# A change to a kernel

A Trainium2 kernel in raw Bass. Each change is traced through the code before it is run; then its result is given, and at the end why.

## The inputs

The reference program's inputs, by name, type and shape:

~~~text
x: float32 [2, 1024, 256]
ctx_1024: float32 [2, 77, 256]
fside_1x16xSxS2_0: float32 [1, 16, 1024, 77]
mask_Bx1x1xS2_ff0: float32 [2, 1, 1, 77]
L0_attn_Wq: float32 [256, 256]
L0_attn_Wk: float32 [256, 256]
L0_attn_Wv: float32 [256, 256]
L0_attn_Wff: float32 [256, 256]
L0_attn_bff: float32 [256]
L0_xattn_Wq: float32 [256, 1024]
L0_xattn_Wk: float32 [256, 1024]
L0_xattn_Wv: float32 [256, 1024]
L0_xattn_Wo: float32 [1024, 256]
L0_xattn_bo: float32 [256]
L0_ffn_ln_g: float32 [256]
L0_ffn_ln_b: float32 [256]
L0_ffn_attn_w: float32 [256, 256]
L0_ffn_attn_b: float32 [256]
L0_ffn_gate_w: float32 [256, 8]
L0_ffn_w1: float32 [8, 256, 1024]
L0_ffn_b1: float32 [8, 1024]
L0_ffn_w2: float32 [8, 1024, 256]
L0_ffn_b2: float32 [8, 256]
L0_ffn_next_w: float32 [256, 256]
L0_ffn_next_b: float32 [256]
L1_attn_adj_rows: int32 [32768]
L1_attn_adj_cols: int32 [32768]
L1_attn_adj_vals: float32 [32768]
L1_attn_wq: float32 [256, 64]
L1_attn_wk: float32 [256, 64]
L1_attn_wv_w: float32 [256, 256]
L1_attn_wv_b: float32 [256]
L1_attn_qkv_w: float32 [256, 1536]
L1_attn_out_w: float32 [512, 256]
L1_attn_out_b: float32 [256]
L1_attn_conv_w: float32 [8, 1, 33, 1]
L1_xattn_Wq: float32 [256, 1024]
L1_xattn_Wk: float32 [256, 1024]
L1_xattn_Wv: float32 [256, 1024]
L1_xattn_Wo: float32 [1024, 256]
L1_ffn_Wg: float32 [8, 256, 256]
L1_ffn_Wu: float32 [8, 256, 256]
L1_ffn_Wd: float32 [8, 256, 256]
L1_ffn_Wr: float32 [256, 8]
L1_ffn_temperature: float32 [1]
~~~

## The kernel

This version passes the check below. Parts that the changes do not touch are left out, as marked.

~~~python
from contextlib import ExitStack
import numpy as np
import concourse.bass as bass
from concourse import mybir
F32 = mybir.dt.float32
F32R = mybir.dt.float32r
BF16 = mybir.dt.bfloat16
I32 = mybir.dt.int32
ALU = mybir.AluOpType
ACT = mybir.ActivationFunctionType
AX = mybir.AxisListType.X
class Signal:
    def __init__(self, sem, raised=0):
        self.sem, self.raised, self.base, self.step = sem, raised, raised, 1
    def up(self):
        self.raised += self.step
        return self.sem, self.step
# ... lines 18 to 26 left out
    def wait_ge(self, signal, n):
        self.wait_value(signal, signal.base + n * signal.step)
# ... lines 29 to 32 left out
    def step(self, ins, signal=None):
# ... lines 34 to 39 left out
class Kernel:
# ... lines 41 to 76 left out
    def over(self, name, first, skip, shape, dt=F32R):
        return self.nc.alloc_sbuf_tensor_at(name, shape, dt, offset=self.places[first] + skip)
def mm(pe, o, l, r, first=True, last=True):
    return pe.e.matmul(o, l, r, start=first, stop=last, skip_group_check=True)
def tt(v, o, a, b, op):
    return v.e.tensor_tensor(o, a, b, op)
# ... lines 83 to 96 left out
    for job in jobs:
        n[job[0]] = out[job] = n.get(job[0], 0) + 1
    return out
class Edges:
    NB = 4
    LOTS = 64
    RING = 5
    def __init__(self, K, c):
        self.K = K
        nc, sb = K.nc, K.sb
        self.adj = nc.dram_tensor("adj", [1024 * 1024 + 128, 1], F32, kind="Internal").ap()
        self.kdram = nc.dram_tensor("adj_key", [256, 128], F32, kind="Internal").ap()
# ... lines 109 to 161 left out
        ins = ts(v, self.PL[:, 2:3], self.PL[:, 0:1], 64.0, None, ALU.is_lt, None)
# ... lines 163 to 167 left out
        ins = ts(v, self.PL[:, 2:3], self.PL[:, 2:3], 2.0 ** 100, None, ALU.mult, None)
# ... lines 169 to 186 left out
        ins = ts(v, self.GP[:, 1:2], self.PL[:, 0:1], -log4, 95 * log4, ALU.mult, ALU.add)
# ... lines 188 to 192 left out
    def edges_sp(self, sp):
        A = self.K.A
# ... lines 195 to 201 left out
    def load_sp(self, sp, i):
        src = self.kdram[self.NB * i:self.NB * i + self.NB, :].rearrange("a e -> (a e)").rearrange("(o n) -> o n", o=1)
# ... lines 204 to 206 left out
        dma(sp, self.KR[:, i % 2, :, :].rearrange("p a e -> p (a e)"),
            src.broadcast_to([128, self.NB * 128])).then_inc(*self.keys_in[i % 2].up())
    def step_pool(self, g, i):
        NB = self.NB
# ... lines 211 to 221 left out
    def sum_two_pe(self, pe, k, bank):
        NB = self.NB
# ... lines 224 to 229 left out
    def sum_two_act(self, s, k, bank):
        NB = self.NB
# ... lines 232 to 262 left out
def transposed(K, pe, src, k, bk, done):
    pe.e.transpose(K.bank(bk)[:, 0:128], src[:, k, 0:128], K.ident[:, :])
    pe.e.transpose(K.bank(bk)[:, 128:256], src[:, k, 128:256], K.ident[:, :]).then_inc(*done.up())
def halves(ap):
    return ap.rearrange("p (c n) -> p c n", c=2)
def norm_dve(K, v, k, src, dst, var_dve, sd_act, done):
# ... lines 269 to 273 left out
    v.e.tensor_scalar(dst, src, st[:, 6:7], st[:, 8:9], ALU.subtract, ALU.mult).then_inc(*done.up())
# ... lines 275 to 282 left out
        ins = v.e.bn_stats(SA[:, i, 0:6], K.X[:, i, :])
    v.step(ins)
    for i in range(16):
        ins = v.e.bn_aggr(SA[:, i, 6:8], SA[:, i, 0:6])
# ... lines 287 to 294 left out
def stage_a(K, block):
    A, X, XT, ident, bank = K.A, K.X, K.XT, K.ident, K.bank
# ... lines 297 to 307 left out
    HL = K.HL
# ... lines 309 to 312 left out
    WP = [sb(c, f"a_{n}", [128, 2, 256]) for n in ("WQ", "WK")]
    WV = sb(c, "a_WV", [128, 2, 256])
# ... lines 315 to 328 left out
    ident_pool, eps_pool, sel_pool, ones_pool, va_pool, wf_pool, ot_pool, wp_dve = K.signals(8)
# ... lines 330 to 438 left out
    nth = numbered(jobs)
    place, couples, singles = {("edges",): 7}, 0, 0
    for job in jobs:
        if job[0] in ("s", "out") or job[:3] == ("prep", 0, 0) or job == ("scale", 15):
            place[job] = 2 * (couples % 2)
            couples += 1
        elif job[0] in ("st", "xt", "prep", "prep_v", "turn", "ctx", "m") or job[0] == "sums":
# ... lines 446 to 448 left out
    for job in jobs:
# ... lines 450 to 456 left out
    def tensor(_):
        free = {}
        def bank_free(bk):
            if bk in free:
                pe.wait_ge(*free[bk])
        for job in jobs:
# ... lines 463 to 471 left out
            elif kind == "prep":
                b, gi, half, which = a
                W = WP[which]
                src = slice(b * 1024 + half * 512, b * 1024 + half * 512 + 512)
# ... lines 476 to 479 left out
                mm(pe, bank(bk), W[:, 1, gi * 128:gi * 128 + 128], XT[:, 1, src], False, True).then_inc(*prep_pe.up())
                free[bk] = (prep_dve, nth[job])
            elif kind == "prep_v":
                b, kt = a
                src = slice(b * 1024 + kt * 128, b * 1024 + kt * 128 + 128)
# ... lines 485 to 488 left out
                mm(pe, bank(bk)[:, 0:256], XT[:, 1, src], WV[:, 1, :], False, True).then_inc(*prepv_pe.up())
# ... lines 490 to 556 left out
            elif kind == "out":
                b, i = a
                pe.wait_ge(ot_pool, 8 * b + 7)
                if i > 3 and b == 0:
                    pe.wait_ge(ot_pool, 8)
# ... lines 562 to 575 left out
    def vector(_):
# ... lines 577 to 586 left out
        for job in jobs:
            kind, *a = job
            bk = place.get(job)
            if kind == "prep":
                b, gi, half, which = a
                H, L = HL[2 * which], HL[2 * which + 1]
                cols = slice(half * 512, half * 512 + 512)
# ... lines 594 to 596 left out
                tt(v, L[:, cols], bank(bk), H[:, cols].bitcast(F32), ALU.subtract).then_inc(*prep_dve.up())
# ... lines 598 to 623 left out
            elif kind == "scale" and a[0] == 15:
                v.wait_ge(sel_pe, 1)
                v.wait_ge(ot_pool, 14)
                v.wait_ge(ou_act, 16)
                for h in range(2):
                    cols = slice(256 * h, 256 * h + 256)
                    ins = v.e.reciprocal(RB[1][:, cols], bank(bk)[:, cols])
                    v.step(ins, rb_dve)
                    tt(v, OT[:, 3, 512 + 256 * h:768 + 256 * h], OU[1][:, cols], RB[1][:, cols], ALU.mult).then_inc(
# ... lines 633 to 661 left out
    def scalar(_):
        s.wait_ge(eps_pool, 1)
        for job in jobs:
            kind, *a = job
            bk = place.get(job)
            if kind in ("xt", "turn"):
                i, = a
                s.wait_ge(xt_pe if kind == "xt" else xn_pe, i + 1)
# ... lines 670 to 672 left out
                s.e.copy(XT[:, :, i * 128:i * 128 + 128], halves(bank(bk)[:, 0:256])).then_inc(
                    *(xt_act if kind == "xt" else xn_act).up())
            elif kind == "prep":
                b, gi, half, which = a
                cols = slice(half * 512, half * 512 + 512)
# ... lines 678 to 680 left out
                s.e.copy(HL[2 * which][:, cols], bank(bk)).then_inc(*prep_act.up())
            elif kind == "ctx":
                b, = a
                s.wait_ge(ct_pe, b + 1)
                s.e.copy(K.CT[:, :, 77 * b:77 * b + 77], halves(bank(bk)[:, 0:154])).then_inc(*ct_act.up())
# ... lines 686 to 692 left out
            elif kind == "prep_v":
# ... lines 694 to 698 left out
                s.e.copy(VA[:, kt, :, 0:16], bank(bk)[:, 0:256].rearrange("p (h d) -> p h d", d=16)).then_inc(*prepv_act.up())
# ... lines 700 to 712 left out
            elif kind == "m":
# ... lines 714 to 717 left out
                s.e.copy(MT[:, u % 2, :], bank(bk)[0:16, 0:128]).then_inc(*mt_act.up())
            elif kind == "turn_ou":
                u, = a
                s.wait_ge(pv_pe, 8 * (u + 1))
                if u > 1:
                    s.wait_ge(s_out, 4 * (u - 1))
                    s.wait_ge(ot_pool, u - 1)
                s.e.copy(OU[u % 2][:, :], bank(7)).then_inc(*ou_act.up())
# ... lines 726 to 745 left out
        for job in jobs:
# ... lines 747 to 769 left out
    def sync(_):
# ... lines 771 to 773 left out
        def load(n, W, landed):
            dma(sp, W, A[n].rearrange("(c p) n -> p c n", p=128)).then_inc(*landed.up())
# ... lines 776 to 784 left out
        for job in jobs:
# ... lines 786 to 828 left out
            elif kind == "recip":
# ... lines 830 to 833 left out
                if u > 1:
                    sp.wait_ge(ot_pool, u - 1)
# ... lines 836 to 841 left out
class Weights:
    def __init__(self, K, WQ, WK, WV=None, WO=None):
        self.WQ, self.WK, self.WV, self.WO = WQ, WK, WV, WO
        self.wq_in, self.wk_in, self.wv_in, self.wo_in = [K.lasting(16) for _ in range(4)]
    def load(self, sp, A, which, name):
        if which in "qk":
            W, landed = (self.WQ, self.wq_in) if which == "q" else (self.WK, self.wk_in)
            for k in range(2):
                dma(sp, W[k], A[name][128 * k:128 * k + 128, :]).then_inc(*landed.up())
        else:
            W, landed = (self.WV, self.wv_in) if which == "v" else (self.WO, self.wo_in)
            dma(sp, W, A[name].rearrange("(c p) n -> p c n", p=128)).then_inc(*landed.up())
def stage_ctx(K, block, pre, scale, W, first):
    A, X, XT, CT, bank = K.A, K.X, K.XT, K.CT, K.bank
# ... lines 856 to 872 left out
    else:
        UU = FB[0:77, 4:8, :, :].rearrange("p t h n -> p (t h n)")[:, 0:4096].rearrange("p (t q d) -> p t q d", t=4, q=4)
        UU2 = [w[0:77, :].rearrange("p (q d) -> p q d", q=4) for w in (*W.WQ, *W.WK)]
# ... lines 876 to 891 left out
    lag = 3 if first else 7
    def schedule():
# ... lines 894 to 905 left out
        for i in range(16 + lag):
# ... lines 907 to 910 left out
            if i == 0 and first:
                for q in range(3):
                    yield "vt", q
# ... lines 914 to 919 stand in the diff
                    yield "exp", i
                    yield "soft", i
                if 2 <= i < 18:
                    yield "out", i - 2
            else:
# ... lines 925 to 931 left out
                    yield "turn", i - 1
                if 4 < i < 20 and i % 4 == 1:
# ... lines 934 to 942 stand in the diff
    for job in jobs:
        if job[0] in ("k", "wt", "vt"):
# ... lines 945 to 954 left out
    def tensor(_):
        K.behind(pe)
        free = {}
        def bank_free(bk):
            for signal, n in free.get(bk, ()):
                pe.wait_ge(signal, n)
        for job in jobs:
            kind, *a = job
            bk = place.get(job)
            if kind in ("k", "vt"):
                q, = a
                WW, landed, done = ((W.WK, W.wk_in, kp_pe) if kind == "k" else
                                    ((W.WV[:, 0, :], W.WV[:, 1, :]), W.wv_in, vp_pe))
                pe.wait_ge(landed, 2 if kind == "k" else 1)
                bank_free(bk)
# ... lines 970 to 975 left out
            elif kind == "wt":
                q, = a
                pe.wait_ge(W.wq_in, 2)
                bank_free(bk)
                for j in range(2):
                    for k in range(2):
                        p = 2 * q + j
                        ins = pe.e.transpose(bank(bk)[:, 256 * j + 128 * k:256 * j + 128 * k + 128],
                                             W.WQ[k][:, 128 * p:128 * p + 128], K.ident[:, :])
                ins.then_inc(*wt_pe.up())
                free[bk] = [(wt_act if q % 2 else wt_dve, q // 2 + 1)]
            elif kind == "m":
# ... lines 988 to 991 left out
                for e in range(2):
                    bank_free(bk + e)
# ... lines 994 to 1000 left out
            elif kind == "u":
                b, q = a
                pe.wait_ge(vp_act, 3)
                pe.wait_ge(W.wo_in, 1)
                for e in range(2):
                    bank_free(bk + e)
                for j in range(2):
                    for e in range(2):
                        ins = mm(pe, bank(bk + e)[0:77, 256 * j:256 * j + 256],
                                 VT[64 * e:64 * e + 64, 2 * q + j, 77 * b:77 * b + 77], W.WO[64 * e:64 * e + 64, 2 * q + j, :])
# ... lines 1011 to 1013 left out
            elif kind == "scores":
# ... lines 1015 to 1017 left out
                for bk, gr in enumerate(groups):
                    bank_free(bk)
# ... lines 1020 to 1068 left out
    def vector(_):
        K.behind(v)
        for job in jobs:
# ... lines 1072 to 1093 left out
            elif kind == "scores":
# ... lines 1095 to 1100 left out
                if first:
# ... lines 1102 to 1105 left out
                    for q, gr in enumerate(groups):
                        tt(v, ss[:, gr, :], ps[q], m[:, gr].unsqueeze(2).broadcast_to([128, gr.stop - gr.start, 77]),
                           ALU.subtract).then_inc(*sub_dve.up())
# ... lines 1109 to 1143 left out
            elif kind == "xt" and first:
                i, = a
                cols = slice(128 * i, 128 * i + 128)
                v.wait_ge(xt_act, i + 1)
                v.wait_ge(u_pe, 8)
                tt(v, K.fine[i // 8][:, :, 128 * (i % 8):128 * (i % 8) + 128], halves(bank(7)[:, 0:256]),
                   K.coarse[:, :, cols].bitcast(F32), ALU.subtract).then_inc(*xl_dve.up())
# ... lines 1151 to 1158 left out
    def scalar(_):
        K.behind(s)
        for job in jobs:
# ... lines 1162 to 1169 left out
            elif kind == "wt" and a[0] % 2:
                q, = a
                s.wait_ge(wt_pe, q + 1)
                s.e.copy(turned(q), bank(bk)).then_inc(*wt_act.up())
            elif kind == "m":
                k, q = a
                s.wait_ge(m_pe, nth[job])
                s.e.copy(*moved(k, q, 1, bk)).then_inc(*m_act.up())
            elif kind == "u":
# ... lines 1179 to 1182 left out
                s.e.copy(*united(b, q, 1, bk)).then_inc(*u_act.up())
# ... lines 1184 to 1195 left out
            elif kind == "turn":
# ... lines 1197 to 1204 left out
                s.e.copy(PT[:, i % 2, 8, :], bank(5)[:, 0:128]).then_inc(*turn_act.up())
                s.e.copy(PT[0:80, i % 2, 9, :], bank(5)[0:80, 128:256]).then_inc(*turn_act.up())
            elif kind == "xt":
                i, = a
                s.wait_ge(xt_pe, i + 1)
                s.e.copy((K.coarse if first else XT)[:, :, i * 128:i * 128 + 128],
# ... lines 1211 to 1218 left out
        for job in jobs:
# ... lines 1220 to 1230 left out
    def sync(_):
# ... lines 1232 to 1236 left out
        if first:
            dma(sp, K.ZB[:, :], A["L0_xattn_bo"].rearrange("(o d) -> o d", o=1).broadcast_to([128, 256])).then_inc(*bo_in.up())
            W.load(sp, A, "v", "L0_xattn_Wv")
            W.load(sp, A, "o", "L0_xattn_Wo")
# ... lines 1241 to 1244 left out
        for job in jobs:
# ... lines 1246 to 1259 left out
        if first:
            sp.wait_ge(xl_dve, 16)
            dma(sp, K.fdram, K.fine[1][:, :, :]).then_inc(*K.fine_out.up())
# ... lines 1263 to 1268 left out
def stage_c(K, block):
    A, X, XT, ident, bank = K.A, K.X, K.XT, K.ident, K.bank
# ... lines 1271 to 1275 left out
    QH = [sb(c, f"c_QH{i}", [128, 512], F32R) for i in range(3)]
    QL = [sb(c, f"c_QL{i}", [128, 512], F32R) for i in range(3)]
    KH = [sb(c, f"c_KH{i}", [128, 1024], F32R) for i in range(2)]
    KL = [sb(c, f"c_KL{i}", [128, 1024], F32R) for i in range(2)]
# ... lines 1280 to 1288 left out
    RB = [sb(c, f"c_RB{i}", [128, 512]) for i in range(2)]
    W0 = K.W0
# ... lines 1291 to 1296 stand in the diff
    WOF, WVF = K.fine[0][:, :, :], K.over("c_WVF", "b_WV", 0, [128, 2, 1024])[:, :, :]
    mdram = K.nc.dram_tensor("c_m", [2, 8, 128], F32R, kind="Internal").ap()
# ... lines 1299 to 1303 left out
    fill_pool, ws_act, ws_dve = K.signals(3)
    fine_in, wo_in = [K.landing() for _ in range(2)]
    k_pe, kh_act, kl_dve, q_pe, qh_act, ql_dve = K.signals(6)
    smax_pe, smax_dve, mrow_dve, mrow_pe, mt_dve = K.signals(5)
    st_pe, st_act, pv_pe, acc_dve, acc_pool, sum_pe, sr_act, rq_dve, rb_dve, ou_act, ot_pool = K.signals(11)
    xv_pe, xv_act, v_pe, v_act, v_dve = K.signals(5)
    wo_pe, wo_dve, var_dve, sd_act, norm_done, stat_dve, xt_pe, xt_act = K.signals(8)
# ... lines 1311 to 1318 stand in the diff
        yield "prep_q", 1
        for b in range(2):
            yield "turn_x", b, 0
            for kt in range(8):
# ... lines 1323 to 1326 left out
                    yield "send", 2
                if b == 0:
# ... lines 1329 to 1335 stand in the diff
                yield "row", 0
                yield "m", 0
# ... lines 1338 to 1343 left out
            for w in range(16 * b, 16 * b + 16):
                first = w == 16 * b
                for n in range(8):
# ... lines 1347 to 1355 stand in the diff
                    if w in (16, 17) and n % 2 == 0:
                        yield "norm", 4 * (w - 16) + n // 2
                    if w in (17, 18) and n % 2 == 0:
                        yield "turn", 4 * (w - 17) + n // 2
                    if n == 1 and not first and w - 2 >= 16 * b:
# ... lines 1361 to 1366 stand in the diff
                        continue
                    ahead = w + 1 if n < 4 else w + 2
                    if ahead < W:
                        yield "s", ahead, (n + 3) % 8
                    if n in (1, 7) and w % 2 == 0 and w + 2 < W:
                        yield "prep_k", w // 2 + 1, n // 7
                    if n == 3 - w % 2 * 2 and w + 2 < W:
# ... lines 1374 to 1379 left out
                    if n == 5 and not first:
                        yield "sum", w - 1
                    if ahead < W:
                        yield "s", ahead, (n + 4) % 8
                    if n == 3 and w + 1 < W:
# ... lines 1385 to 1396 stand in the diff
            yield "sum", w
            yield "scale", w - 1
# ... lines 1399 to 1411 left out
    nth = numbered(jobs)
    def chained(w):
# ... lines 1414 to 1429 stand in the diff
            high, low = WS[w]
# ... lines 1431 to 1455 stand in the diff
                kh, qt = divmod(j, 4)
                pe.wait_ge(qh_act, w + 1)
                pe.wait_ge(kh_act, 2 * P + kh + 1)
                bank_free(0)
                for h in range(2):
                    rows = slice(64 * h, 64 * h + 64)
                    ins = mm(pe, bank(h), QH[w % 3][rows, qt * 128:qt * 128 + 128],
                             KH[P % 2][rows, 512 * kh:512 * kh + 512])
                ins.then_inc(*smax_pe.up())
                free[0] = (smax_dve, nth[job])
            elif kind == "m":
                w, = a
                pe.wait_ge(mrow_dve, w + 1)
                bank_free(7)
                pe.e.transpose(bank(7)[0:8, 0:128], MM[:, :], ident[:, :]).then_inc(*mrow_pe.up())
                free[7] = (mt_dve, w + 1)
            elif kind == "st":
                w, kt = a
                P, t = w // 2, 8 * w + kt
                bk = 2 + 2 * (t % 2)
                cols = slice(kt * 128, kt * 128 + 128)
                pe.wait_ge(ql_dve, w + 1)
                pe.wait_ge(kl_dve, 2 * P + kt // 4 + 1)
                bank_free(bk)
                bank_free(bk + 1)
                for i, (left, right) in enumerate(((KH[P % 2][:, cols], QH[w % 3]), (KH[P % 2][:, cols], QL[w % 3]),
                                                   (KL[P % 2][:, cols], QH[w % 3]), (ON[:, :], MR[w % 3]))):
# ... lines 1483 to 1489 left out
            elif kind == "pv":
# ... lines 1491 to 1496 left out
                if kt == 0:
                    bank_free(6)
# ... lines 1499 to 1501 left out
                                 PB[(t + i) % NP][:, h, :], kt + i == 0, kt + i == 7)
                ins.then_inc(*pv_pe.up())
# ... lines 1504 to 1510 stand in the diff
                ins.then_inc(*sum_pe.up())
                free[7] = (rb_dve, w // 16 + 1) if direct(w) else (sr_act, chained(w))
            elif kind == "turn_x":
                b, kt = a
                bk = 6 + kt % 2
                bank_free(bk)
                transposed(K, pe, X, 8 * b + kt, bk, xv_pe)
                free[bk] = (xv_act, nth[job])
            elif kind == "prep_v":
# ... lines 1520 to 1522 left out
                for h in range(2):
                    bk = 2 + 2 * (kt % 2) + h
                    bank_free(bk)
                    mm(pe, bank(bk), xk[:, 0, :], W0.WV[:, 0, 512 * h:512 * h + 512], True, False)
                    mm(pe, bank(bk), xk[:, 1, :], W0.WV[:, 1, 512 * h:512 * h + 512], False, True).then_inc(*v_pe.up())
                    free[bk] = (v_dve if h else v_act, nth[job])
# ... lines 1529 to 1535 stand in the diff
                    ins = mm(pe, bank(bk)[:, 0:256], OT[:, p, t % 8 * 128:t % 8 * 128 + 128], W0.WO[:, p, :], p == 0, p == 7)
                ins.then_inc(*wo_pe.up())
                free[bk] = (wo_dve, t + 1)
            elif kind == "turn":
                t, = a
                bk = turn_bank(t)
                bank_free(bk)
# ... lines 1543 to 1570 stand in the diff
                v.wait_ge(smax_pe, nth[job])
                v.e.reduce_max(MX[:, w % 2, :, qt, kh], bank(0, 2).rearrange("p (h n) -> p h n", h=2), AX,
                               negate=True).then_inc(*smax_dve.up())
            elif kind == "add":
                w, more = a
# ... lines 1576 to 1582 stand in the diff
                   ALU.add).then_inc(*acc_dve.up())
            elif kind == "row":
                w, = a
# ... lines 1586 to 1595 left out
            elif kind == "sum" and direct(a[0]):
                w, = a
                v.wait_ge(sum_pe, w + 1)
                v.wait_ge(ot_pool, w - 1)
# ... lines 1600 to 1630 left out
                v.step(v.e.bn_stats(K.SA[:, t, 0:6], X[:, t, :]))
                v.e.bn_aggr(K.SA[:, t, 6:8], K.SA[:, t, 0:6]).then_inc(*stat_dve.up())
    def scalar(_):
# ... lines 1634 to 1662 stand in the diff
                s.wait_ge(st_pe, t + 1)
                if t >= NP:
                    s.wait_ge(pv_pe, (t - NP) // 2 + 1)
# ... lines 1666 to 1668 left out
            elif kind == "turn_ou":
# ... lines 1670 to 1677 left out
                s.e.copy(OT[:, p, qh * 512:qh * 512 + 512], bank(6)).then_inc(*ou_act.up())
            elif kind == "sum" and not direct(a[0]):
# ... lines 1680 to 1683 left out
                s.e.copy(SR[:, :], bank(7)).then_inc(*sr_act.up())
            elif kind == "turn_x":
                b, kt = a
                s.wait_ge(xv_pe, nth[job])
                if kt < 4:
                    s.wait_ge(q_pe, 16 * b + 2)
                if nth[job] > 4:
                    s.wait_ge(v_pe, 2 * (nth[job] - 4))
                s.e.copy(halves(K.LS[:, kt % 4, :]), halves(bank(6 + kt % 2)[:, 0:256])).then_inc(*xv_act.up())
            elif kind == "prep_v":
# ... lines 1694 to 1697 left out
                s.e.copy(VV[:, kt, 0:512], bank(2 + 2 * (kt % 2))).then_inc(*v_act.up())
# ... lines 1699 to 1703 left out
            elif kind == "turn":
                t, = a
                s.wait_ge(xt_pe, t + 1)
                s.e.copy(XT[:, :, t * 128:t * 128 + 128], halves(bank(turn_bank(t))[:, 0:256])).then_inc(*xt_act.up())
    def gpsimd(_):
# ... lines 1709 to 1712 left out
        for job in jobs:
            kind, *a = job
            if kind == "send":
                E.send(g, a[0])
            elif kind == "acc":
# ... lines 1718 to 1724 stand in the diff
                b, u = divmod(w, 16)
                p, qh = divmod(u, 2)
                ot = OT[:, p, qh * 512:qh * 512 + 512]
                if direct(w):
# ... lines 1729 to 1732 left out
                g.step(tt(g, ot, ot, RB[w % 2][:, :], ALU.mult), ot_pool)
    def sync(_):
        K.behind(sp)
        for job in jobs:
# ... lines 1737 to 1749 left out
            elif kind == "fetch":
                n, = a
                if n == 1:
                    sp.wait_ge(q_pe, 18)
                    dma(sp, W0.WO, A["L0_xattn_Wo"].rearrange("(c p) n -> p c n", p=128)).then_inc(*wo_in.up())
                else:
# ... lines 1756 to 1758 left out
                    else:
                        sp.wait_ge(q_pe, 16)
# ... lines 1761 to 1770 left out
            elif kind == "recip":
# ... lines 1772 to 1775 left out
                if w > 1:
                    sp.wait_ge(ot_pool, w - 1)
# ... lines 1778 to 1783 left out
def row(K, name, n=256):
    return K.A[name].rearrange("(o d) -> o d", o=1).broadcast_to([128, n])
def stage_f(K, block):
    A, X, XT, bank = K.A, K.X, K.XT, K.bank
# ... lines 1788 to 1848 left out
        for job in jobs:
# ... lines 1850 to 1929 left out
        for job in jobs:
# ... lines 1931 to 1997 left out
    def scalar(_):
# ... lines 1999 to 2001 left out
        for job in jobs:
# ... lines 2003 to 2009 left out
            elif kind == "turn_g":
                t, = a
                s.wait_ge(gt_pe, t + 1)
                s.e.copy(GT[:, :, t * 128:t * 128 + 128], halves(bank(6 + t % 2)[:, 0:256])).then_inc(*gt_act.up())
# ... lines 2014 to 2031 left out
            elif kind == "xt":
# ... lines 2033 to 2035 left out
                s.e.copy(XT[:, :, i * 128:i * 128 + 128], halves(bank(xt_bank(n))[:, 0:256])).then_inc(*xt_act.up())
# ... lines 2037 to 2039 left out
    def sync(_):
        K.behind(sp)
        def load(name, W, landed):
            dma(sp, W, A[name].rearrange("(c p) n -> p c n", p=128)).then_inc(*landed.up())
# ... lines 2044 to 2061 left out
class Ahead:
# ... lines 2063 to 2072 left out
        self.K = K
    def load(self, sp, A, landed):
        for name, W in (("L1_attn_qkv_w", self.WA[:, :, :]), ("L1_attn_wv_w", self.WVW[:, :, :]),
                        ("L1_attn_out_w", self.WOUT[:, :, :]), ("L1_attn_wq", self.WQK[:, :, 0:64]),
                        ("L1_attn_wk", self.WQK[:, :, 64:128])):
            dma(sp, W, A[name].rearrange("(c p) n -> p c n", p=128)).then_inc(*landed.up())
# ... lines 2079 to 2081 left out
def stage_d(K, block, W1, tiles):
    A, X, XT, bank = K.A, K.X, K.XT, K.bank
# ... lines 2084 to 2111 left out
    WQ, WK, WV, WO = tiles
# ... lines 2113 to 2126 left out
    q_pe, q_act, adj_pe, ar_dve, x2_dve = K.signals(5)
# ... lines 2128 to 2208 left out
    nth = numbered(jobs)
    place, n = {}, 4
    for job in jobs:
        if job[0] in ("wt", "v", "m", "b", "s3", "t3", "w3", "s1", "t1", "o"):
# ... lines 2213 to 2215 left out
        elif job[0] in ("e", "et", "qk", "adj"):
# ... lines 2217 to 2221 left out
    def tensor(_):
        K.behind(pe)
        free = {}
        def bank_free(bk):
            for signal, n in free.get(bk, ()):
                pe.wait_ge(signal, n)
        def product(o, left, right, done):
            for p in range(4):
                for h in range(2):
                    rows = slice(64 * h, 64 * h + 64)
                    ins = mm(pe, o[rows, p, :], left[rows, p, :], right[rows, p, :])
            ins.then_inc(*done.up())
        for job in jobs:
# ... lines 2235 to 2423 left out
            elif kind == "qk":
# ... lines 2425 to 2428 left out
                ins.then_inc(*q_pe.up())
# ... lines 2430 to 2444 left out
    def vector(_):
# ... lines 2446 to 2452 left out
        for job in jobs:
# ... lines 2454 to 2467 left out
            elif kind == "a2":
# ... lines 2469 to 2471 left out
                tt(v, a2, ps, sm[:, 0, :].unsqueeze(2).broadcast_to([128, 8, 64]), ALU.subtract).then_inc(*a2s_dve.up())
# ... lines 2473 to 2498 left out
            elif kind == "xz":
# ... lines 2500 to 2504 left out
                sst(v, t, I4, 7.0, low(0), ALU.mult, ALU.subtract).then_inc(*t7_dve.up())
            elif kind == "p15":
                it, = a
                v.wait_ge(p15_pe, it + 1)
                sst(v, t, I4, 15.0, low(2), ALU.mult, ALU.subtract).then_inc(*t15_dve.up())
            elif kind == "p13":
                it, = a
                v.wait_ge(p13_pe, it + 1)
                sst(v, t, I4, 13.0, low(3), ALU.mult, ALU.subtract).then_inc(*t13_dve.up())
# ... lines 2514 to 2534 left out
            elif kind == "s1":
# ... lines 2536 to 2542 left out
                tt(v, SS[:, k, :, :], ps, s1[:, k, 0, :].unsqueeze(2).broadcast_to([128, 8, 64]),
                   ALU.subtract).then_inc(*s1_dve.up())
# ... lines 2545 to 2591 left out
    def scalar(_):
        K.behind(s)
        for job in jobs:
            kind, *a = job
            bk = place.get(job)
            if kind == "wt" and not a[0]:
                w, j = a
                s.wait_ge(wt_pe, nth[job])
                s.e.copy(WT[w][:, 2 * j:2 * j + 2, :], bank(bk).rearrange("p (q n) -> p q n", q=2)).then_inc(*wt_act.up())
# ... lines 2601 to 2608 left out
            elif kind == "v":
                i, = a
                s.wait_ge(v_pe, i + 1)
                s.e.copy(VV[:, i, :], bank(bk)).then_inc(*v_act.up())
# ... lines 2613 to 2694 left out
    X, XT, SA, bank = K.X, K.XT, K.SA, K.bank
# ... lines 2696 to 2790 left out
class Experts:
    def __init__(self, K, tiles):
        WQ, WK, WV, WO = [t[:, :, :].rearrange("p a n -> p (a n)") for t in tiles]
# ... lines 2794 to 2813 left out
def stage_h(K, block, out):
    A, X, XT, SA, bank = K.A, K.X, K.XT, K.SA, K.bank
# ... lines 2816 to 2824 left out
    HL = [sb(c, f"h_HL{i}", [128, 2, 512], F32R) for i in range(2)]
# ... lines 2826 to 2834 left out
    up_pe, silu_act, pr_dve, hh_act, hl_dve, down_pe, acc_dve = K.signals(7)
# ... lines 2836 to 2870 left out
    split = {job: n for n, job in enumerate([job for job in jobs if job[0] == "split_w"], 1)}
# ... lines 2872 to 2875 left out
        for job in jobs:
# ... lines 2877 to 2942 left out
        for job in jobs:
# ... lines 2944 to 3010 left out
        for job in jobs:
# ... lines 3012 to 3069 left out
def build(nc, A, out):
    with ExitStack() as ctx:
        K = Kernel(nc, ctx, A)
        PS = ctx.enter_context(nc.psum_tensor("PS", [128, 4096], F32))
        K.bank = lambda i, n=1: PS[:, 512 * i:512 * (i + n)]
        K.X = K.sb(ctx, "X", [128, 16, 256])
        K.XT = K.sb(ctx, "XT", [128, 2, 2048])
        K.ident = K.sb(ctx, "ident", [128, 128])
        K.epsc = K.sb(ctx, "epsc", [128, 1])
        K.onesf = K.sb(ctx, "onesf", [128, 128])
        K.ZB = K.sb(ctx, "ZB", [128, 256])
        K.stt = K.sb(ctx, "stt", [128, 4, 16])
        K.LS = K.sb(ctx, "LS", [128, 4, 256])
        K.SA = K.sb(ctx, "SA", [128, 16, 10])
        K.CT = K.sb(ctx, "CT", [128, 2, 154])
        K.EE = K.sb(ctx, "e_EE", [128, 256])
        K.IXE = K.sb(ctx, "e_IX", [128, 256], I32)
        parts = ExitStack()
        K.HL = [K.sb(parts, f"a_{n}", [128, 1024], F32R) for n in ("QH", "QL", "KH", "KL")]
        QH, QL, KH, KL = [t[:, :].bitcast(F32) for t in K.HL]
        K.W0 = Weights(K, (QH, QL), (KH, KL))
        ectx = ExitStack()
        K.edges = Edges(K, ectx)
        with nc.Block() as block:
# ... lines 3094 to 3106 left out
            WQ, WK, WV = [K.sb(last, "g_" + n, [128, 2, 1024]) for n in ("WQ", "WK", "WV")]
            WO = K.sb(last, "g_WO", [128, 8, 256])
# ... lines 3109 to 3118 left out
_T = {"L0_attn_Wq": "L0_attn_WqT", "L0_attn_Wk": "L0_attn_WkT", "L0_attn_Wv": "L0_attn_WvT", "L0_attn_Wff": "L0_attn_WffT"}
_UNUSED = ("L0_ffn_gate_w",)
def kernel(**inputs):
# ... lines 3122 to 3125 left out
    for name in inputs:
        if name in _UNUSED:
            continue
        if name == "L1_attn_conv_w":
# ... lines 3130 to 3135 left out
            A["conv_toeplitz"] = nc.dram_tensor("in_conv", a.shape, F32, kind="ExternalInput").ap()
            continue
        a = np.asarray(inputs[name])
        key = name
        if name in _T:
            a, key = a.T, _T[name]
# ... lines 3142 to 3145 left out
        A[key] = nc.dram_tensor(f"in_{key}", a.shape, mybir.dt.from_np(a.dtype), kind="ExternalInput").ap()
# ... lines 3147 to 3150 left out
~~~

## The check

Each version is built for the chip and then run in the instruction-level simulator with its race detector on. The run must end, and the outputs must be finite and agree with the reference within bounds. A version can fail by a data race, a semaphore race, a deadlock, NaN or inf, wrong values, a read of memory that it has not written, or a refusal by the build. The simulator fills memory that was never written with NaN and refuses most reads of bytes that still belong to an earlier tile.

## Change 1, to the kernel above

~~~diff
--- before.py
+++ after.py
@@ -914,6 +914,8 @@
                 for q in range(4):
                     yield "u", 0, q
             if first:
+                if 6 <= i < 9:
+                    yield "xt", 2 * i - 12
                 if 1 <= i < 17:
                     yield "turn", i - 1
                 if i < 16:
@@ -934,9 +936,8 @@
                     yield "root", (i - 5) // 4
                 if 5 < i < 20 and i % 4 == 2:
                     yield "norm", (i - 6) // 4
-            for t in (range(2 * i - 12, min(2 * i - 10, i - 2)) if first and 6 <= i < 10 else range(i - lag, i - lag + 1)):
-                if t >= 0 and not (first and i < 6):
-                    yield "xt", t
+            if i >= (6 if first else lag):
+                yield "xt", 2 * i - 11 if first and i < 9 else i - lag
     jobs = list(schedule())
     nth = numbered(jobs)
     place, n = {}, 0
@@ -1291,6 +1292,7 @@
     MX = sb(c, "c_MX", [128, 2, 2, 4, 2])
     MM = sb(c, "c_MM", [128, 8])
     MT = sb(c, "c_MT", [8, 2, 128], F32R)
+    whole = [K.over("c_" + n, first, 0, [128, 2, 1024], F32) for n, first in (("WQ", "a_QH"), ("WK", "a_KH"))]
     split_w = K.over("c_WS", "LS", 0, [128, 2, 2, 2, 128])
     WS = [[split_w[:, w, part, :, :] for part in range(2)] for w in range(2)]
     XH = [K.coarse[:, k, :] for k in range(2)]
@@ -1311,8 +1313,14 @@
     W = 32
     def direct(w):
         return w % 16 == 15
+    def lead(w):
+        return 7 if direct(w) else 2
+    def leads(w):
+        return sum(map(lead, range(w)))
     def schedule():
-        yield "split", 0
+        for w in (1, 0):
+            yield "coarse", 0, w
+            yield "fine", 0, w
         yield "prep_k", 0, 0
         yield "prep_q", 0
         yield "prep_k", 0, 1
@@ -1329,7 +1337,9 @@
                     yield "s", 0, kt
                     if kt >= 4:
                         yield "s", 1, kt - 4
-            yield "split", 8 * b + 1
+            for w in (1, 0):
+                yield "coarse", 8 * b + 1, w
+                yield "fine", 8 * b + 1, w
             if b:
                 yield "fetch", 2
             if b == 0:
@@ -1347,9 +1357,9 @@
                     yield "st", w, n
                     if n == 5 and w + 1 < W:
                         yield "m", w + 1
-                    if n in (3, 4):
+                    if 3 <= n < lead(w) + 3:
                         yield "add", w, n - 3
-                    if n > 3:
+                    if n - 1 > lead(w):
                         yield "acc", w, n - 1
                     if n == 0 and not first:
                         yield "acc", w - 1, 7
@@ -1361,6 +1371,8 @@
                         yield "recip", w - 2
                     if n == 4 and not first and w - 2 >= 16 * b:
                         yield "scale", w - 2
+                    if w % 2 and w % 16 != 15 and w // 2 + 2 < 16 and 2 < n < 7:
+                        yield ("coarse", "fine")[(n - 3) % 2], w // 2 + 2, n < 5
                     if n == 6 and w in (13, 15):
                         yield "fetch", w // 14
                     if n % 2 == 0:
@@ -1385,12 +1397,11 @@
                         yield "row", w + 1
                     if n == 7 and not first:
                         yield "spread", w - 1
-                    if n == 5 and w % 2 and w % 16 != 15 and w // 2 + 2 < 16:
-                        yield "split", w // 2 + 2
                     if n in (1, 3, 5):
                         yield "send", 1
             w = 16 * b + 15
-            yield "acc", w, 7
+            yield "add", w, 5
+            yield "add", w, 6
             yield "pv", w, 6
             yield "turn_ou", w
             yield "recip", w - 1
@@ -1414,16 +1425,16 @@
         return w + 1 - (w + 1) // 16
     def added(t):
         w, n = divmod(t, 8)
-        return (acc_dve, 2 * w + max(n, 1)) if n < 3 else (acc_pool, 5 * w + n - 2)
+        return (acc_dve, leads(w) + max(n, 1)) if n <= lead(w) else (acc_pool, 7 * w - leads(w) + n - lead(w))
     def tensor(_):
         K.behind(pe)
         free = {}
         def bank_free(bk):
             if bk in free:
                 pe.wait_ge(*free[bk])
-        def product(w, P, src):
+        def product(w, P, bk, src):
             b = P // 8
-            pe.wait_ge(ws_dve, P + 1)
+            pe.wait_ge(ws_dve, 2 * P + 2 - w)
             if b:
                 pe.wait_ge(fine_in, 2 if P > 8 else 1)
             fine = WVF if P > 8 else WOF
@@ -1431,25 +1442,27 @@
             parts = [(W, part, k) for k in range(2) for W, part in (
                 (high, XH[k][:, src]), (low, XH[k][:, src]), (high, fine[:, k, src.start - 1024 * b:src.stop - 1024 * b]))]
             for q, (W, part, k) in enumerate(parts):
-                ins = mm(pe, bank(7), W[:, k, :], part, q == 0, q == 5)
+                ins = mm(pe, bank(bk), W[:, k, :], part, q == 0, q == 5)
             return ins
         for job in jobs:
             kind, *a = job
             if kind == "prep_k":
                 P, half = a
                 b, p = divmod(P, 8)
+                bk = prep_bank(P, True)
                 src = slice(b * 1024 + half * 512, b * 1024 + half * 512 + 512)
-                bank_free(7)
-                product(1, P, src).then_inc(*k_pe.up())
-                free[7] = (kl_dve, nth[job])
+                bank_free(bk)
+                product(1, P, bk, src).then_inc(*k_pe.up())
+                free[bk] = (kl_dve, nth[job])
             elif kind == "prep_q":
                 w, = a
                 b, u = divmod(w, 16)
                 p, qh = divmod(u, 2)
+                bk = prep_bank(w // 2, False)
                 src = slice(b * 1024 + qh * 512, b * 1024 + qh * 512 + 512)
-                bank_free(7)
-                product(0, w // 2, src).then_inc(*q_pe.up())
-                free[7] = (ql_dve, w + 1)
+                bank_free(bk)
+                product(0, w // 2, bk, src).then_inc(*q_pe.up())
+                free[bk] = (ql_dve, w + 1)
             elif kind == "s":
                 w, j = a
                 P = w // 2
@@ -1504,7 +1517,9 @@
                 free[6] = (ou_act, w + 1)
             elif kind == "sum":
                 w, = a
-                pe.wait_ge(acc_pool, 5 * (w + 1))
+                pe.wait_ge(acc_dve, leads(w + 1))
+                if not direct(w):
+                    pe.wait_ge(acc_pool, 7 * (w + 1) - leads(w + 1))
                 bank_free(7)
                 for h in range(2):
                     ins = mm(pe, bank(7)[64 * h:64 * h + 64, :], K.onesf[:, 0:64], AC[w % 2][:, h, :])
@@ -1529,7 +1544,7 @@
             elif kind == "out":
                 t, = a
                 bk = 2 + t % 4
-                pe.wait_ge(ot_pool, 16 * (t // 8 + 1))
+                pe.wait_ge(ot_pool, 16 * (t // 8) + 15 + t % 8 // 4)
                 pe.wait_ge(wo_in, 1)
                 bank_free(bk)
                 for p in range(8):
@@ -1543,28 +1558,27 @@
                 pe.wait_ge(norm_done, t + 1)
                 transposed(K, pe, X, t, bk, xt_pe)
                 free[bk] = (xt_act, t + 1)
-    def weight(w, P, k):
-        return (W0.WQ, W0.WK)[w][k][:, P % 8 * 128:P % 8 * 128 + 128]
+    def prep_bank(P, key):
+        return 7 if P or key else 6
+    def weight(w, P):
+        return whole[w][:, :, P % 8 * 128:P % 8 * 128 + 128]
     def vector(_):
         K.behind(v)
         for job in jobs:
             kind, *a = job
-            if kind == "split":
-                P, = a
-                v.wait_ge(ws_act, P + 1)
-                for w in range(2):
-                    for k in range(2):
-                        ins = tt(v, WS[w][1][:, k, :], weight(w, P, k), WS[w][0][:, k, :].bitcast(F32), ALU.subtract)
-                ins.then_inc(*ws_dve.up())
+            if kind == "fine":
+                P, w = a
+                v.wait_ge(ws_act, 2 * P + 2 - w)
+                tt(v, WS[w][1], weight(w, P), WS[w][0].bitcast(F32), ALU.subtract).then_inc(*ws_dve.up())
             elif kind == "prep_k":
                 P, half = a
                 cols = slice(half * 512, half * 512 + 512)
                 v.wait_ge(kh_act, nth[job])
-                tt(v, KL[P % 2][:, cols], bank(7), KH[P % 2][:, cols].bitcast(F32), ALU.subtract).then_inc(*kl_dve.up())
+                tt(v, KL[P % 2][:, cols], bank(prep_bank(P, True)), KH[P % 2][:, cols].bitcast(F32), ALU.subtract).then_inc(*kl_dve.up())
             elif kind == "prep_q":
                 w, = a
                 v.wait_ge(qh_act, w + 1)
-                tt(v, QL[w % 3][:, :], bank(7), QH[w % 3][:, :].bitcast(F32), ALU.subtract).then_inc(*ql_dve.up())
+                tt(v, QL[w % 3][:, :], bank(prep_bank(w // 2, False)), QH[w % 3][:, :].bitcast(F32), ALU.subtract).then_inc(*ql_dve.up())
             elif kind == "s":
                 w, j = a
                 kh, qt = divmod(j, 4)
@@ -1576,7 +1590,7 @@
                 t = 8 * w + more
                 v.wait_ge(st_act, t + 2)
                 if more:
-                    v.wait_ge(acc_dve, 2 * w + 1)
+                    v.wait_ge(acc_dve, leads(w) + more)
                 elif w > 1:
                     v.wait_ge(sum_pe, w - 1)
                 tt(v, AC[w % 2][:, :, :], (AC[w % 2] if more else PB[t % NP])[:, :, :], PB[(t + 1) % NP][:, :, :],
@@ -1634,29 +1648,28 @@
         K.behind(s)
         for job in jobs:
             kind, *a = job
-            if kind == "split":
-                P, = a
-                if P:
+            if kind == "coarse":
+                P, w = a
+                if P and w:
+                    s.wait_ge(k_pe, 2 * P)
+                elif P:
                     s.wait_ge(q_pe, 2 * P)
                 if P % 8 == 1:
                     s.wait_ge(v_pe, 16 * (P // 8 + 1))
-                for w in range(2):
-                    for k in range(2):
-                        ins = s.e.copy(WS[w][0][:, k, :], weight(w, P, k))
-                ins.then_inc(*ws_act.up())
+                s.e.copy(WS[w][0], weight(w, P)).then_inc(*ws_act.up())
             elif kind == "prep_k":
                 P, half = a
                 cols = slice(half * 512, half * 512 + 512)
                 s.wait_ge(k_pe, nth[job])
                 if P > 1:
                     s.wait_ge(st_pe, 16 * (P - 1))
-                s.e.copy(KH[P % 2][:, cols], bank(7)).then_inc(*kh_act.up())
+                s.e.copy(KH[P % 2][:, cols], bank(prep_bank(P, True))).then_inc(*kh_act.up())
             elif kind == "prep_q":
                 w, = a
                 s.wait_ge(q_pe, w + 1)
                 if w > 2:
                     s.wait_ge(st_pe, 8 * (w - 2))
-                s.e.copy(QH[w % 3][:, :], bank(7)).then_inc(*qh_act.up())
+                s.e.copy(QH[w % 3][:, :], bank(prep_bank(w // 2, False))).then_inc(*qh_act.up())
             elif kind == "st":
                 w, kt = a
                 t = 8 * w + kt
@@ -1718,7 +1731,7 @@
                 w, kt = a
                 t = 8 * w + kt
                 g.wait_ge(st_act, t + 1)
-                g.wait_ge(acc_dve, 2 * (w + 1))
+                g.wait_ge(acc_dve, leads(w + 1))
                 g.step(tt(g, AC[w % 2][:, :, :], AC[w % 2][:, :, :], PB[t % NP][:, :, :], ALU.add), acc_pool)
             elif kind == "scale":
                 w, = a
~~~

### Trace

1. Hunks in order.
   - `stage_ctx` schedule: for `first`, `xt` jobs 0, 2, 4 move to the front of trips 6 to 8. Touches bank 7, `xt_act`, `xl_dve`.
   - The tail of the same loop yields the remaining `xt` jobs.
   - `whole`: new names `c_WQ`, `c_WK` over `a_QH` and `a_KH`, F32 [128, 2, 1024].
   - `lead`, `leads`: DVE adds per window, 2 or 7.
   - `split` becomes `coarse` and `fine` per weight: `WS`, `ws_act`, `ws_dve`.
   - `add`/`acc` conditions: `AC`, `PB`, `acc_dve`, `acc_pool`. In-window split jobs move to n = 3..6.
   - Window end: `acc w,7` becomes `add` 5 and 6.
   - `added`, `product`, `prep_bank`: first `prep_q` pair moves to bank 6.
   - `sum` and `out` waits; `weight`; DVE, ACT and Pool handlers.

2. `xt` enumeration. Before: i=6 gives 0,1; i=7 gives 2,3; i=8 gives 4,5; i=9 gives `range(6, min(8,7))` = 6; then i-3. After: front 0, 2, 4; tail `2 * i - 11` = 1, 3, 5; i=9 gives 6; i=18 gives 15. All 16 appear once, in the same order, so `xt_act, i + 1` and `xl_dve` 16 keep their meaning. Non-first: i>=7 gives 0..15, as before.

3. Can `xt 4` at the front of i=8 stand ahead of its producer? `out 4` is yielded at i=6, and all of trip 7 lies between. `xt 5` at the tail of i=8 already follows `out 5` of i=7 by one trip. The DVE half waits `u_pe, 8`; every place a `u` job can be yielded lies above the insertion point, since the `first` branch holds only turn, exp, soft and out. The PE wait of this `xt` is left out, so it cannot be quoted, but the job gap shows no cycle.

4. Do `c_WQ` and `c_WK` cover the right bytes? `K.HL` allocates QH, QL, KH, KL one after another, each 1024 x 4 = 4096 bytes per partition. `[128, 2, 1024]` is 8192 bytes: chunk 0 is QH, chunk 1 is QL. `Weights.load` wrote `W[k]` from rows 128k, so `whole[0][:, k, cols]` is `W0.WQ[k][:, cols]`. The second entry likewise covers KH and KL. The bytes are written by DMA under the old name and read under the new one; these are fixed SBUF addresses and no instruction fills them between. The allocator's left-out body is unseen; 4096 is a multiple of any likely padding.

5. Operands. `s.e.copy(WS[w][0], weight(w, P))` is [128,2,128] F32 to F32R in SBUF, and the DVE subtract has the same shape on all three operands, all starting at partition 0. The Trainium skill's VectorE page warns about two SBUF inputs in different quadrants; these share one.

6. Counts of the split. Jobs run (P,1), then (P,0). `2 * P + 2 - w` gives 2P+1 for K and 2P+2 for Q: P=0 gives 1, 2; P=15 gives 31, 32. In the window the tuple is coarse/True at n=3, fine/True at n=4, coarse/False at n=5, fine/False at n=6. True indexes as 1. The yield stands before the even-n `continue`, so n=4 and n=6 are reached.

7. Is `WS` overwritten while read? Coarse (P,1) waits `k_pe, 2 * P`. At w=1, P=2: `k_pe` 4, from `prep_k 1,1` at w=0, n=7. Coarse (2,0) waits `q_pe` 4. The line that yields `prep_q` is left out, but its guard `n == 3 - w % 2 * 2` places it at n=1 of w=1, ahead of n=5. Last: w=27, P=15 needs `k_pe` 30, from w=26. P=9 at batch 1 needs `k_pe` 18 (w=14) and `v_pe` 32. The low half is written by DVE only after `ws_act`, which follows those waits.

8. `WS` lies over `LS`. `turn_x` waits `q_pe, 16 * b + 2`. In batch 0 that follows both `prep_k 0` halves in the PE queue; in batch 1, `prep_q 17` at w=15 follows `prep_k 8,1` at w=14. The Trainium skill's TensorE page says matmuls complete in program order, so K readers are done too. DVE's low-half writes precede the products through `ws_dve`. Closed.

9. Bank 6. `prep_bank(0, False)` is 6, all others 7. `prep_q 0` sets `free[6] = (ql_dve, 1)`; `prep_q 1` waits it and sets 2; `turn_x 0,0` takes bank 6 after `ql_dve` 2. `turn_x 0,1` takes bank 7 after `kl_dve` 2. ACT and DVE read through the same function, and DVE waits `qh_act` or `kh_act`, so the two readers do not meet in one bank. Does a previous-stage reader still hold bank 6? `K.behind(pe)` precedes; its body is left out. Within stage c the order closes.

10. Adds. Ordinary w: n=3,4 add 0,1; acc 3..6 at n=4..7; acc 7 in the next window. That is 2 + 5. For w=15 and 31: n=3..7 add 0..4, tail 5, 6; `n - 1 > 7` never holds, and the next window is `first`, so `acc w - 1, 7` is skipped. That is 7 + 0. Add `more` takes `PB[t+1]`, so PB 0..7 are each summed once.

11. Thresholds. `leads(15)` = 30, `leads(16)` = 37, `leads(17)` = 39. Add 6 of w=15 waits `acc_dve` 36, its six predecessors. Pool at w=16 waits 39. `7*w - leads(w)` at w=15 is 75 = 5 x 15, at w=16 still 75. `added`: w=15, n=7 gives `acc_dve` 37; w=14, n=7 gives `acc_pool` 70 + 5 = 75. `sum` of w=15 waits 37, of w=14 waits `acc_dve` 30 and `acc_pool` 75. All match.

12. Reuse of `AC[1]` by w=15: add 0 waits `sum_pe, 14`, the sum of w=13, which waited its Pool adds. Later adds follow by `acc_dve`. No Pool access remains there.

13. Can the longer DVE chain deadlock with ACT over `PB`? Add n-3 reads PB n-2 and stands at step n; `st n` needs PB n-NP, released at step n-NP+2, earlier for NP at least 3. The pair-wise `pv` reuse already needs about that depth; NP's value is left out. Adds 5 and 6 wait `st_act` 8w+7 and 8w+8, both issued at n<=7.

14. `out`: t=0..3 reads columns 0..511 of every p, which is qh=0, u = 0, 2, .., 14. u=14 is the fifteenth `scale`; `ot_pool` 15 covers it. t=4..7 reads u=15 and waits 16. Batch 1: 31 and 32. Are scales in increasing w? `scale w - 2` in the window and then `scale w - 1`, then the last one; Pool publishes each through `g.step(..., ot_pool)`. Closed.

15. Weighing. Every printed count, bank and overlay agrees. The riskiest new accesses are the early `out` read, closed by `16 * (t // 8) + 15 + t % 8 // 4`, and the reads of `c_WQ`, closed by the consecutive `K.HL` allocation. Remaining doubt lies in left-out lines: the waits of the earlier `xt` jobs and the body of `K.behind`. The forecast is a pass.

Verdict before the run: it passes the check (chance of passing: 84 in 100).

### Result

The version read memory that it had not written, or went out of bounds.

~~~text
RuntimeError: Attempt to read data for sbuf tensor c_WK_8777 (id: 116) accessed memory that's potentially conflicting with
  - a_KH (line 76, 
~~~

## Trying a fix

The message, cut after `a_KH (line 76,`, refuses a read through `c_WK`: its bytes still belong to the earlier tile `a_KH`. `K.W0` is built on views of `K.HL`, so `Weights.load` fills these bytes as `a_KH` and `a_KL`. The added `whole` line only gives them a second name in stage c. The first job, `coarse` (0, 1), copies from `weight(1, 0)`, with no write through `c_WK` before it; `c_WQ` has the same slip at `coarse` (0, 0). Step 4 saw both names but judged addresses alone. The load must write the names that are read. Building `K.W0` on `whole` gives its loads and printed readers one name, and keeps one copy and one subtract per weight; going back to `W0.WQ[k]` would split them again.

~~~diff
--- before.py
+++ after.py
@@ -1293,5 +1293,5 @@
     MM = sb(c, "c_MM", [128, 8])
     MT = sb(c, "c_MT", [8, 2, 128], F32R)
-    whole = [K.over("c_" + n, first, 0, [128, 2, 1024], F32) for n, first in (("WQ", "a_QH"), ("WK", "a_KH"))]
+    whole = K.whole
     split_w = K.over("c_WS", "LS", 0, [128, 2, 2, 2, 128])
     WS = [[split_w[:, w, part, :, :] for part in range(2)] for w in range(2)]
@@ -3101,5 +3101,6 @@
         K.HL = [K.sb(parts, f"a_{n}", [128, 1024], F32R) for n in ("QH", "QL", "KH", "KL")]
         QH, QL, KH, KL = [t[:, :].bitcast(F32) for t in K.HL]
-        K.W0 = Weights(K, (QH, QL), (KH, KL))
+        K.whole = [K.over("c_" + n, first, 0, [128, 2, 1024], F32) for n, first in (("WQ", "a_QH"), ("WK", "a_KH"))]
+        K.W0 = Weights(K, *[(w[:, 0, :], w[:, 1, :]) for w in K.whole])
         ectx = ExitStack()
         K.edges = Edges(K, ectx)
~~~

The loads now write `c_WQ` and `c_WK`, and stage c reads those names, so the bytes change owner before the first `coarse`. Addresses, shapes, waits and space stay the same. The risks are a left-out line that reads the loaded weights through `K.HL`, padding between the `K.HL` tiles, and a second fault in the moved banks or counts that the early stop hid. The printed code shows none of these, so a pass is likely. Chance of passing: 80 in 100.

The patched version passed the check.

The run bears out that loading and reading the weights under one name satisfies the check. The patched version was not run on a chip. The patch adds no wait and, if the `K.HL` tiles are adjacent, moves the same bytes, so it only quiets the check. It gives up nothing of the change. Both edits were tested together, as were the change's banks and counts. The calls that load the query and key weights of `K.W0` are left out, so that these loads fill the bytes is read from the printed body of `Weights.load` and from the message. In the printed lines, `QH, QL, KH, KL = ...` no longer has a reader.

## Why change 1 failed

The deciding rule is the check's: most reads are refused when their bytes still belong to an earlier tile, whatever address the two names share. Before the change, `weight(w, P, k)` read `W0.WQ` or `W0.WK`, the views that the load had written, so reader and writer agreed.

On a chip the name does not exist. Each half is 1024 × 4 = 4096 bytes and the tensors are allocated in sequence, so if they lie adjacent, both versions read the same bytes. Only the checker objects; a chip run of this is not run.

The trace in hindsight. Step 4 went wrong. It wrote "The bytes are written by DMA under the old name and read under the new one" and then closed on "these are fixed SBUF addresses". That tests the address, while the check asks which tile the bytes belong to.

The printed code showed the difference. `c_WS` lies over `LS`, but a Scalar copy and a Vector subtract fill it under its own name before the products read it. In the failing version `c_WQ` and `c_WK` appear in the printed lines only as sources in `weight`. Looking for their first writer would have found none there. The patched version supplies that writer by building `K.W0` on the overlays.

Step 4 also rested adjacency on "any likely padding", which is a guess. Step 15 named the `c_WQ` reads as risky and closed them by allocation order, repeating the error. Step 10 also slips in giving w=31 a next window: `W` is 32, so only w=15 has one, and the tally of 7 + 0 is the same. The counts of steps 2, 6, 7, 11, 12 and 14 hold on a recount.

To carry over. When a change reads bytes through an overlay tensor, find the write that filled those bytes under that tensor before the read, or read them under the tensor that was written; matching addresses do not satisfy this checker.
